# A change to a kernel

A Trainium2 kernel in Tile for eight cores. Each change is traced through the code before it is run; then its result is given, and at the end why.

## The inputs

From the reference program:

~~~python
kernel_name = 'mk_xattn_seq_d2_seqx_r8_a01c1d'
~~~

The reference program's inputs, by name, type and shape, before any split over the cores:

~~~text
x: bfloat16 [2, 512, 128]
ctx_768: bfloat16 [2, 154, 96]
L0_xattn_Wq: bfloat16 [128, 128]
L0_xattn_bq: bfloat16 [128]
L0_xattn_Wk: bfloat16 [96, 128]
L0_xattn_bk: bfloat16 [128]
L0_xattn_Wv: bfloat16 [96, 128]
L0_xattn_bv: bfloat16 [128]
L0_xattn_Wo: bfloat16 [128, 128]
L0_xattn_bo: bfloat16 [128]
L0_xattn_ln_g: bfloat16 [128]
L0_xattn_ln_b: bfloat16 [128]
L0_xattn_W1: bfloat16 [128, 512]
L0_xattn_b1: bfloat16 [512]
L0_xattn_W2: bfloat16 [512, 128]
L0_xattn_b2: bfloat16 [128]
L1_xattn_Wq1: bfloat16 [128, 1024]
L1_xattn_Wk1: bfloat16 [128, 1024]
L1_xattn_Wv1: bfloat16 [128, 1024]
L1_xattn_Wo1: bfloat16 [1024, 128]
L1_xattn_bo1: bfloat16 [128]
L1_xattn_Wq2: bfloat16 [128, 1024]
L1_xattn_Wk2: bfloat16 [96, 1024]
L1_xattn_Wv2: bfloat16 [96, 1024]
L1_xattn_Wo2: bfloat16 [1024, 128]
L1_xattn_bo2: bfloat16 [128]
L1_xattn_Wp: bfloat16 [128, 1024]
L1_xattn_bp: bfloat16 [1024]
L1_xattn_Wf: bfloat16 [512, 128]
L1_xattn_bf: bfloat16 [128]
L1_xattn_g1: bfloat16 [128]
L1_xattn_b1: bfloat16 [128]
L1_xattn_g2: bfloat16 [128]
L1_xattn_b2: bfloat16 [128]
L1_xattn_g3: bfloat16 [128]
L1_xattn_b3: bfloat16 [128]
~~~

## The kernel

This version passes the check below. Parts that the changes do not touch are left out, as marked.

~~~python
import numpy as np
import ml_dtypes
from concourse import mybir
import concourse.bass as bass
AF = mybir.ActivationFunctionType
OP = mybir.AluOpType
BF = mybir.dt.bfloat16
F32 = mybir.dt.float32
P = 128
SAFE_LO, SAFE_HI = 1e-30, 1e30
EXPSET = "natural_log_exp_and_others"
GELUSET = "gelu_and_others"
def input_shard_spec():
    return {
        "x": ("core_a", ("core_b", "hbm"), None),
        "ctx_768": ("core_a", None, None),
        "L1_xattn_Wq1": (None, ("core_a", "core_b", "hbm")),
        "L1_xattn_Wk1": (None, ("core_a", "core_b", "hbm")),
        "L1_xattn_Wq2": (None, ("core_b", "hbm")),
        "L1_xattn_Wk2": (None, ("core_b", "hbm")),
        "L1_xattn_Wv2": (None, ("core_b", "hbm")),
    }
def _consts():
    p = np.arange(P)
    bd = (p[:, None] // 32 == p[None, :] // 32).astype(np.float32)
    h = np.arange(16)
    live = (p[:, None] % 32 < 26)
    m0 = ((p[:, None] // 32 == h[None, :] // 4) & live).astype(np.float32)
    m2 = ((p[:, None] // 32 == h[None, :] % 4) & live).astype(np.float32)
    mj = ((p[:, None] // 8) % 4 == np.arange(4)[None, :]).astype(np.float32)
    hm = (p[:, None] // 8 == h[None, :]).astype(np.float32)
    return np.concatenate([bd, m0, m2, mj, hm], axis=1).astype(ml_dtypes.bfloat16)
def _ind4():
    ind4 = np.zeros((4, 4, P))
    for c in range(4):
        ind4[c, c] = 1
    return ind4.reshape(4, 512).astype(ml_dtypes.bfloat16)
def kernel(tc, ins, outs):
    nc = tc.nc
# ... lines 40 to 49 left out
    with (
        tc.sbuf_pool(name="w", bufs=1) as wp,
        tc.sbuf_pool(name="a", bufs=1) as ap,
        tc.sbuf_pool(name="d", bufs=2) as dp,
        tc.sbuf_pool(name="e", bufs=9) as ep,
        tc.sbuf_pool(name="f", bufs=1) as fp,
        tc.psum_pool(name="pm", bufs=2) as pm,
        tc.psum_pool(name="po", bufs=2) as po,
        tc.psum_pool(name="pss", bufs=2) as pss,
    ):
        def after(inst, first):
            tc.add_manual_dep(inst.ins, first.ins.name,
                              mybir.DependencyInfo(mybir.DependencyClass.NoSync, mybir.DependencyReason.DATA),
                              reason="order")
        def wt(name, shape, src, eng):
            t = wp.tile(shape, BF, name=name)
            last[0] = eng.dma_start(out=t[:], in_=src)
            if eng is nc.gpsimd:
                after(last[0], idi)
            return t
        last = [None]
        def row(src, n=1):
            return src[:].rearrange("(a f) -> a f", a=n)
        zero = wp.tile([P, 8], BF, name="zero")
        seen = wp.tile([P, 2, 8], BF, name="seen")
        nc.vector.memset(zero[:], 0.0)
        zf = wp.tile([P, P], BF, name="zf")
        nc.vector.memset(zf[:], 0.0)
        def fill(t, n, prev):
            for _ in range(n):
                if t.dtype == BF:
                    m = nc.tensor.transpose(t, zf[:], zf[:])
                else:
                    m = nc.tensor.matmul(t, lhsT=zf[:], rhs=zf[:], start=True, stop=True)
                if prev is not None:
                    after(m, prev)
            return m
        seent = pm.tile([P, P], F32, tag="m", name="seenp")
        seenp = seent[0:1, 0:1]
        sni = nc.tensor.matmul(seenp, lhsT=zero[:, 0:1], rhs=zero[:, bass.ds(slot0, 1)], start=True, stop=True)
        ident_t = wp.tile([P, P], BF, name="ident")
        nc.vector.memset(ident_t[:], 0.0)
        vlist = [("bq", L0), ("bv", L0), ("ln_g", L0), ("ln_b", L0),
                 ("g1", L1), ("b1", L1), ("g2", L1), ("b2", L1), ("g3", L1), ("b3", L1)]
        vc = wp.tile([P, len(vlist)], BF, name="vc")
        idi = nc.gpsimd.affine_select(out=ident_t[:], in_=ident_t[:], compare_op=OP.not_equal, fill=1.0, base=0,
                                      pattern=[[-1, P]], channel_multiplier=1)
        ident = ident_t[:]
        mj16 = wp.tile([P, 4, 4], F32, name="mj16")
        nc.vector.memset(mj16[:], 1.0)
        for base, sign in ((0, -1), (7, 1)):
            sel = nc.gpsimd.affine_select(out=mj16[:], in_=mj16[:], compare_op=OP.is_ge, fill=0.0, base=base,
                                          pattern=[[8 * sign, 4], [32 * sign, 4]], channel_multiplier=-sign)
            after(sel, idi)
            idi = sel
        col = {(n, f is L0): i for i, (n, f) in enumerate(vlist)}
        rows = wp.tile([1, 5, P], BF, name="rows")
        rlist = [("bo", L0), ("b2", L0), ("bo1", L1), ("bo2", L1), ("bf", L1)]
        roff = {n: i for i, (n, f) in enumerate(rlist)}
        def vload(n, f, eng):
            i = col[(n, f is L0)]
            last[0] = eng.dma_start(out=vc[:, i:i + 1], in_=f(n)[:].rearrange("(p a) -> p a", a=1))
            if eng is nc.gpsimd:
                after(last[0], idi)
        def rload(n, f, eng):
            last[0] = eng.dma_start(out=rows[:, roff[n], :], in_=row(f(n)))
# ... lines 116 to 151 left out
        rload("bo2", L1, sp)
        vload("g3", L1, sp)
        vload("b3", L1, sp)
        wpp = wt("wpp", [P, 1024], L1("Wp")[:, :], sp)
        bpr = wt("bpr", [4, 2, P], L1("bp").rearrange("(a c f) -> c a f", a=2, c=4), sp)
        wf = wt("wf", [P, 4, P], L1("Wf").rearrange("(c p) f -> p c f", p=P), sp)
# ... lines 158 to 163 left out
        ones = wp.tile([1, P], BF, name="ones")
        onesc = wp.tile([P, 1], BF, name="onesc")
        nc.vector.memset(onesc[:], 1.0)
        nc.vector.memset(ones[:], 1.0)
        eps = wp.tile([P, 1], F32, name="eps")
        nc.vector.memset(eps[:], 1e-5)
        mhalf = wp.tile([P, 1], F32, name="mhalf")
        nc.vector.memset(mhalf[:], -0.5)
        v0m = ap.tile([P, 16, 9], BF, name="v0m")
        v0l = ap.tile([P, 16, 9], BF, name="v0l")
        vo = ap.tile([P, 16, 65], BF, name="vo")
        ctxT = ap.tile([96, 160], BF, name="ctxT")
        KM, KL, VM, VL, XW = 0, 512, 640, 900, 965
        xco = ap.tile([P, XW], BF, name="xco")
# ... lines 178 to 184 left out
        def misc(shape, dt=F32, nm="m"):
            return pm.tile(shape, dt, tag="m", name=nm)
        def rowbias(ps, n, start, stop):
            nc.tensor.matmul(ps, lhsT=ones[:, 0:ps.shape[0]], rhs=rows[:, roff[n], :], start=start, stop=stop)
        def c_(n, l0=False):
            i = col[(n, l0)]
            return vc[:, i:i + 1]
        nc.vector.tensor_copy(seen[:, 0, 0:1], zero[:, bass.ds(slotv, 1)])
        after(nc.gpsimd.tensor_copy(seen[:, 1, 0:1], zero[:, bass.ds(slotp, 1)]), gpl)
        fill(seent[:], 6, sni)
        tcx = misc([96, 2, 80], BF, nm="tcx")
        for i in range(2):
            tci = nc.tensor.transpose(tcx[:, i, 0:77], cx[:, i, :], ident[0:77, 0:77])
        nc.vector.tensor_copy(ctxT[:, 0:154].rearrange("p (a b) -> p a b", a=2), tcx[:, :, 0:77])
        tx = misc([P, P], BF, nm="tx")
        fill(tx[:], 3, tci)
        txi = nc.tensor.transpose(tx[:], x0[:], ident)
        xT = ap.tile([P, P], BF, name="xT")
        xti = nc.vector.tensor_copy(xT[:], tx[:])
        ctxl4 = ap.tile([96, 4, 32], BF, name="ctxl4")
        ctxL = ctxl4[:].rearrange("p a b -> p (a b)")
        qps = pss.tile([P, P], F32, tag="s", name="qps")
        kpl = po.tile([P, P], F32, tag="o", name="kpl")
        kpm = [po.tile([P, P], F32, tag="o", name="kpm"), pss.tile([P, P], F32, tag="s", name="kpm")]
        fill(kpm[0][:], 1, txi)
        kpi = txi
        for t, rhs in ((kpm[0], ctxT[:, 0:128]), (kpm[1], ctxT[:, 0:128]), (kpl, ctxT[:, 128:160].unsqueeze(1).broadcast_to([96, 4, 32]))):
            mm = nc.tensor.matmul(t[:], lhsT=wk0[:], rhs=rhs, start=True, stop=True)
            after(mm, kpi)
            kpi = mm
        fi = fill(qps[:], 1, kpi)
        qpi = nc.tensor.matmul(qps[:], lhsT=wq0[:], rhs=xT[:], start=True, stop=True)
        after(qpi, fi)
        mjf = ap.tile([P, 4], F32, name="mjf")
        after(nc.vector.tensor_reduce(mjf[:], mj16[:], axis=mybir.AxisListType.X, op=OP.add), xti)
        kb = [ap.tile([P, n, P], BF, name="kb%d" % i) for i, n in enumerate((2, 1, 1))]
        kbi = nc.vector.tensor_tensor(kb[0][:], kpm[0][:].unsqueeze(1).broadcast_to([P, 2, P]),
                                      mjf[:, 0:2].unsqueeze(2).broadcast_to([P, 2, P]), op=OP.mult)
        prev, kbi = kbi, nc.vector.tensor_scalar(kb[1][:, 0, :], kpm[0][:], scalar1=mjf[:, 2:3], scalar2=None, op0=OP.mult)
        after(kbi, prev)
        nc.scalar.activation(kb[2][:, 0, :], kpm[1][:], AF.Copy, scale=mjf[:, 3:4])
        q0 = ap.tile([P, P], BF, name="q0")
        nc.scalar.activation(q0[:], qps[:], AF.Identity, bias=c_("bq", True))
        k0l = ap.tile([P, P], BF, name="k0l")
        k0l4 = ap.tile([P, 4, P], BF, name="k0l4")
        kli = nc.vector.tensor_tensor(k0l[:], kpl[:], bd, op=OP.mult)
        after(kli, kbi)
        kli = nc.vector.tensor_tensor(k0l4[:], k0l[:].unsqueeze(1).broadcast_to([P, 4, P]),
                                      mj.unsqueeze(2).broadcast_to([P, 4, P]), op=OP.mult)
        sc0 = float(8 ** -0.5)
        el = ap.tile([P, 512], BF, name="el")
        e0 = ap.tile([P, 4, 512], BF, name="e0")
        vps = misc([P, 2, P], nm="vps")
        fi = fill(vps[:, 0, :], 6, qpi)
        def scores0(gq, js, prev):
            s = pss.tile([P, 2, 4, P], F32, tag="s", name="s")
            for i, j in enumerate(js):
                for u in range(2):
                    g = gq * 2 + u
                    lhsT = kb[max(j - 1, 0)][32 * g:32 * g + 32, j if j < 2 else 0, :]
                    s0i = nc.tensor.matmul(s[:, u, i, :], lhsT=lhsT, rhs=q0[32 * g:32 * g + 32, :],
                                           start=True, stop=True, tile_position=(32 * g, 0))
                    after(s0i, prev)
            n = len(js)
            exp0(e0[:, 2 * gq:2 * gq + 2, P * js[0]:P * (js[0] + n)], s[:, :, 0:n, :].rearrange("p u b f -> p u (b f)"))
            return s0i
        def exp0(dst, src):
            ei = nc.scalar.activation(dst, src, AF.Exp, scale=sc0)
            after(ei, tables["last"])
            tables["last"] = ei
        s0i = scores0(0, (2, 3), scores0(0, (0, 1), fi))
        sl = po.tile([P, 4, P], F32, tag="o", name="sl")
        s0i = fill(sl[:, 0, :], 5, s0i)
        for j in range(4):
            sli = nc.tensor.matmul(sl[:, j, :], lhsT=k0l4[:, j, :], rhs=q0[:], start=True, stop=True)
# ... lines 260 to 267 left out
        nc.vector.tensor_tensor(v0l[:, :, 0:8], vps[:, 1, :].rearrange("p (h d) -> p h d", h=16),
                                m0.unsqueeze(2).broadcast_to([P, 16, 8]), op=OP.mult)
        k2 = ap.tile([P, 2, 160], BF, name="k2")
        t = misc([P, 2, 160], nm="k2ps")
# ... lines 272 to 276 left out
        v2p = [nc.tensor.matmul(t[:, 0], lhsT=ctxT[:, 0:128], rhs=wv2[:], start=True, stop=True),
               nc.tensor.matmul(t[:, 1], lhsT=ctxL, rhs=wv2[:], start=True, stop=True)]
        acts = [nc.scalar.copy(vmo[:, :, 0:64], t[:, 0])]
        for j in range(4):
            js = slice(32 * j, 32 * j + 32)
            acts.append(nc.scalar.copy(vlo[js, 0:64], t[js, 1, j, :]))
        wT = ap.tile([P, 4, P], BF, name="wT")
        def wturn(a, ws, pe=None, dve=None):
            t = misc([P, 2, P], BF, nm="wTp")
            for i, w in enumerate(ws):
                tr = nc.tensor.transpose(t[:, i, :], w, ident)
                if pe is not None:
                    after(tr, pe)
            ev = (nc.vector.tensor_copy if dve is not None else nc.scalar.copy)(wT[:, a:a + 2, :], t[:])
            if dve is None:
                acts.append(ev)
            if dve is not None:
                after(ev, dve)
            return tr
        wk1g = wp.tile([P, P], BF, name="wk1g")
        wki = nc.gpsimd.tensor_scalar(wk1g[:], wk1[:], scalar1=c_("g1"), scalar2=None, op0=OP.mult)
        after(wki, gpl)
        w1g = wp.tile([P, 512], BF, name="w1g")
        nc.gpsimd.tensor_scalar(w1g[:], w1[:], scalar1=c_("ln_g", True), scalar2=None, op0=OP.mult)
        for a in acts:
            after(a, tables["last"])
            tables["last"] = a
        identf = wp.tile([P, P], F32, name="identf")
        after(nc.vector.tensor_copy(identf[:], ident), kli)
        o0 = po.tile([P, 16, 9], F32, tag="o", name="o0")
        fill(o0[:].rearrange("p a b -> p (a b)")[:, 0:P], 7, k2i)
        terms = [(e0, h, h) for h in range(8)] + [(el, j, slice(j, 16, 4)) for j in range(4)] + [(e0, h, h) for h in range(8, 16)]
        o0i = None
        for n, (t, k, h) in enumerate(terms):
            prev = o0i
            lhsT = el[:, k * P:(k + 1) * P] if t is el else e0[:, k // 4, (k % 4) * P:(k % 4 + 1) * P]
            o0i = nc.tensor.matmul(o0[:, h, :], lhsT=lhsT, rhs=(v0l if t is el else v0m)[:, h, :],
                                   start=(n == 0), stop=(n == len(terms) - 1), skip_group_check=True)
            if prev is not None:
                after(o0i, prev)
            if n == 11:
                after(v2p[0], o0i)
                after(v2p[1], v2p[0])
                o0i = v2p[1]
        rall = ap.tile([P, 48, 1], F32, name="rall")
        r0 = rall[:, 0:16]
        nc.vector.reciprocal(r0, o0[:, :, 8:9])
        a0 = ap.tile([P, P], BF, name="a0")
        nc.vector.tensor_tensor(a0[:].rearrange("p (h d) -> p h d", h=16), o0[:, :, 0:8],
                                r0.broadcast_to([P, 16, 8]), op=OP.mult)
        hpst = [pss.tile([P, 8, P], F32, tag="s", name="hps") for _ in range(2)]
        hbi = o0i
        for hps, ks in zip(hpst, ((0, 1), (1, 4))):
            hb = [nc.tensor.matmul(hps[:, 0:ks[1] - ks[0], :], lhsT=b1r[:], rhs=ind4[:, P * ks[0]:P * ks[1]], start=True, stop=False,
                                   skip_group_check=True)]
            for k in range(*ks):
                hb.append(nc.tensor.matmul(hps[:, k - ks[0], :], lhsT=w1[:, k * P:(k + 1) * P], rhs=c_("ln_b", True).broadcast_to([P, P]),
                                           start=False, stop=False, skip_group_check=True))
            if ks[0] == 0:
# ... lines 336 to 344 left out
        aT = ap.tile([P, P], BF, name="aT")
        ati = nc.vector.tensor_scalar(aT[:], ta[:], scalar1=c_("bv", True), scalar2=None, op0=OP.add)
        ops = po.tile([P, P], F32, tag="o", name="ops")
        rbi = nc.tensor.matmul(ops[:], lhsT=ones[:], rhs=rows[:, roff["bo"], :], start=True, stop=False)
# ... lines 349 to 351 left out
        dve_last, zti = [None], [None]
        hti, mvi, hni, tpi = [None], [None], [None], [None]
        def layernorm_T(src, gname, bname, l0, tag, then_gelu, keep=None, mid=None, tp=None, z=None, hold=None, root=None):
            st = dp.tile([P, 6], F32, name="st", tag="st")
            mv = dp.tile([P, 2], F32, name="mv", tag="mv")
            nc.vector.bn_stats(st[:], src)
            mvi[0] = nc.vector.bn_aggr(mv[:], st[:])
            lv = dp.tile([P, 1], F32, name="lv", tag="lv")
            rs = dp.tile([P, 1], F32, name="rs", tag="rs")
            if root is not None:
                dve_last[0] = nc.vector.tensor_scalar(lv[:], mv[:, 1:2], scalar1=1e-5, scalar2=None, op0=OP.add)
                root.tensor_tensor(rs[:], lv[:], mhalf[:], op=OP.pow)
            else:
                ln = nc.scalar.activation(lv[:], mv[:, 1:2], AF.Ln, bias=eps[:])
                ex = nc.scalar.activation(rs[:], lv[:], AF.Exp, scale=-0.5)
            if tables and root is None:
                after(ln, tables["last"])
                tables["last"] = ex
                if then_gelu:
                    tables["last"] = nc.scalar.preload_act_table_set(GELUSET)
                    after(tables["last"], ex)
            if keep is not None:
                kpi_ = nc.vector.tensor_copy(keep, src)
                after(kpi_, mvi[0] if root is None else dve_last[0])
                src = keep
                dve_last[0] = kpi_
            if mid is not None:
                mid()
            hn = dp.tile([P, P], BF, name="hn", tag="hn")
            if hold is not None:
                hold = dve_last[0]
            hni[0] = nc.vector.tensor_scalar(hn[:], src, scalar1=mv[:, 0:1], scalar2=rs[:], op0=OP.subtract, op1=OP.mult)
            if hold is not None:
                after(hni[0], hold)
            if tp is None:
                tp = misc([P, P], BF, nm="tp")
            tpi[0] = nc.tensor.transpose(tp[:], hn[:], ident)
            if z is not None:
                zti[0] = nc.vector.tensor_copy(z, tp[:])
                if gname is None:
                    hti[0] = zti[0]
                    return None
            hT = ap.tile([P, P], BF, name="hT" + tag)
            hti[0] = nc.vector.tensor_scalar(hT[:], tp[:], scalar1=c_(gname, l0), scalar2=c_(bname, l0),
                                             op0=OP.mult, op1=OP.add)
            return hT
        fps = po.tile([P, P], F32, tag="o", name="fps")
        xo = ap.tile([P, P], F32, name="xo")
        def residual0():
            after(nc.vector.tensor_tensor(xo[:], ops[:], x0[:], op=OP.add), mvi[0])
        mps = []
        for u in range(2):
            t = misc([P, P], nm="mps")
            mpi = nc.tensor.matmul(t[:], lhsT=wT[64 * u:64 * u + 64, 0, :], rhs=wT[64 * u:64 * u + 64, 1, :],
                                   start=True, stop=True, tile_position=(64 * u, 0))
            after(mpi, opi)
            mps.append(t)
        for m in hb:
            after(m, mpi)
            mpi = m
        fi = fill(hpst[0][:, 4, :], 1, mpi)
        mpi = nc.tensor.matmul(fps[:], lhsT=ones[:], rhs=rows[:, roff["b2"], :], start=True, stop=False)
        after(mpi, fi)
        fill(hpst[0][:, 4, :], 5, mpi)
        zT0 = ap.tile([P, P], BF, name="zT0")
        layernorm_T(ops[:], None, None, True, "0", True, None, residual0, None, zT0[:])
        mo = ap.tile([P, 2 * P], BF, name="mo")
        for u in range(2):
            after(nc.vector.tensor_copy(mo[:, u * P:(u + 1) * P], mps[u][:]), mvi[0])
        mall = ap.tile([P, 8, 2 * P], BF, name="mall")
        with tc.collective(replica_groups=groups, shared_outs=[mall[:]], sems=1) as cc:
            (recv,) = cc.sems
            cc.remote_dma_broadcast_einops(mall[:], mo[:], remote_sem=recv, repeat="R p f -> S p R f")
            cc.wait_inc(recv, 16, acquire=[mall[:]])
        after(nc.tensor.matmul(fps[:], lhsT=identf[:], rhs=xo[:], start=False, stop=False), tpi[0])
        tp1 = misc([P, P], BF, nm="tp")
        hg = ap.tile([P, 4, P], BF, name="hg")
        for k in range(4):
            hmm = nc.tensor.matmul(hpst[k > 0][:, k - (k > 0), :], lhsT=w1g[:, k * P:(k + 1) * P], rhs=zT0[:], start=False,
                                   stop=(k in (0, 3)), skip_group_check=True)
        for a, b in ((0, 1), (1, 3), (3, 4)):
            gl = nc.scalar.activation(hg[:, a:b, :], hpst[a > 0][:, a - (a > 0):b - (a > 0), :], AF.Gelu)
            after(gl, tables["last"])
            tables["last"] = gl
        tables["last"] = nc.scalar.preload_act_table_set(EXPSET)
        after(tables["last"], gl)
        fill(tp1[:], 5, hmm)
        for c in range(4):
            f4 = nc.tensor.matmul(fps[:], lhsT=hg[:, c, :], rhs=w2[:, c, :], start=False, stop=(c == 3))
        x1 = ap.tile([P, P], F32, name="x1")
        fill(tp1[:], 18, f4)
        zT = ap.tile([P, P], BF, name="zT")
        xnT = layernorm_T(fps[:], "g1", "b1", False, "1", False, x1[:], None, tp1, zT[:], root=nc.gpsimd)
        gT = ap.tile([P, 16, P], BF, name="gT")
        gmm = [None]
        def dchain(inst):
            if dve_last[0] is not None:
                after(inst, dve_last[0])
            dve_last[0] = inst
        def gproj(g):
            t = pm.tile([P, 4, P], F32, tag="m", name="gps") if g % 2 == 0 else po.tile([P, 4, P], F32, tag="o", name="gps")
            if g == 0:
                fill(t[:, 0, :], 5, tpi[0])
            for i in range(4):
                h = 4 * g + i
                gmm[0] = nc.tensor.matmul(t[:, i, :], lhsT=mall[:, h // 2, (h % 2) * P:(h % 2 + 1) * P], rhs=xnT[:],
                                          start=True, stop=True)
                after(gmm[0], smm[0])
            dchain(nc.vector.tensor_copy(gT[:, 4 * g:4 * g + 4, :], t[:]))
        def vproj(b):
            t = pm.tile([P, 8, 64], F32, tag="m", name="vp") if b == 0 else po.tile([P, 8, 64], F32, tag="o", name="vp")
            vpi = nc.tensor.matmul(t[:], lhsT=xnT[:], rhs=wv1[:, 512 * b:512 * b + 512], start=True, stop=True)
            after(vpi, gmm[0])
            smm[0] = vpi
            if b == 0:
                nc.scalar.copy(vo[:, 0:8, 0:64], t[:])
            else:
                dchain(nc.vector.tensor_copy(vo[:, 8:16, 0:64], t[:]))
        smm = [tpi[0]]
        dve_last[0] = hti[0]
        gproj(0)
        vproj(0)
        gproj(1)
        vproj(1)
        wpg = wp.tile([P, 1024], BF, name="wpg")
        dchain(nc.vector.tensor_scalar(wpg[:], wpp[:], scalar1=c_("g3"), scalar2=None, op0=OP.mult))
        xall = ap.tile([P, 8, P], BF, name="xall")
        va = [ap.tile([P, 8, 260], BF, name="va%d" % g) for g in range(4)]
        xka = ap.tile([P, 8, VM], BF, name="xka")
        xva = ap.tile([P, 8, XW - VM], BF, name="xva")
        own = [vo[:, 4 * g:4 * g + 4, :].rearrange("p a d -> p (a d)") for g in range(4)]
        xg = ap.tile([P, 8, P], BF, name="xg")
        cg = ap.tile([96, 8, 160], BF, name="cg")
        moves = [(xall, zT[:])] + list(zip(va, own)) + [(xka, xco[:, 0:VM]), (xva, xco[:, VM:XW]), (xg, x0[:]), (cg, ctxT[:])]
        vx = [ap.tile([P, 4, 260], BF, name="vx%d" % g) for g in range(4)]
        def take(g):
            dchain(nc.vector.tensor_copy(vx[g][:], va[g][:, bass.ds(slotv, 4), :]))
        cct = tc.collective(replica_groups=groups, shared_outs=[m[0][:] for m in moves], sems=len(moves) - 1)
        cc = cct.__enter__()
        def send(k):
            cc.remote_dma_broadcast_einops(moves[k][0][:], moves[k][1], remote_sem=cc.sems[min(k, 7)], repeat="R p f -> S p R f")
        def recv_(k):
            cc.wait_inc(cc.sems[k], 16, acquire=[moves[k][0][:]])
        send(0)
        recv_(0)
        for k in range(1, 5):
            send(k)
        recv_(1)
        def xslot(c):
            return xall[:, bass.ds(slot0 + c, 1), :].rearrange("p a f -> p (a f)")
        on = ap.tile([P, 16, 64], BF, name="on")
        oT = ap.tile([P, 8, P], BF, name="oT")
        def vslot(c, g, i):
            return vx[g][:, c, 65 * i:65 * i + 65]
        pe_last = [None]
        def chain(inst):
            if pe_last[0] is not None:
                after(inst, pe_last[0])
            pe_last[0] = inst
        def achain(inst):
            after(inst, tables["last"])
            tables["last"] = inst
        def norm(ops_, g, base, on, late=None):
            r = rall[:, base + 4 * g:base + 4 * g + 4]
            dchain(nc.vector.reciprocal(r, ops_[:, :, 64:65]))
            if late is not None:
                late.append((ops_, r, g))
                return
            dchain(nc.vector.tensor_tensor(on[:, 4 * g:4 * g + 4, :], ops_[:, :, 0:64], r.broadcast_to([P, 4, 64]), op=OP.mult))
        def turn(g, on, oT, tag="m", n=0):
            t = {"m": pm, "s": pss, "o": po}[tag].tile([P, 2, P], BF, tag=tag, name="oTp") if isinstance(tag, str) else tag
            if n:
                pe_last[0] = fill(t[:, 0, :], n, pe_last[0])
            for i in range(2):
                chain(nc.tensor.transpose(t[:, i, :], on[:, 4 * g + 2 * i:4 * g + 2 * i + 2, :].rearrange("p a d -> p (a d)"), ident))
            return oT[:, 2 * g:2 * g + 2, :], t[:]
        def evac(d, s, eng):
            if eng == "d":
                dchain(nc.vector.tensor_copy(d, s))
            else:
                achain(nc.scalar.copy(d, s))
        def proj(g, oT, wo, y):
            for i in range(2):
                k = 2 * g + i
                chain(nc.tensor.matmul(y, lhsT=oT[:, k, :], rhs=wo[:, k, :], start=False, stop=(k == 7)))
        cells = [(g, c) for g in range(4) for c in range(4)]
        groups_ = [cells[0:1]] + [cells[k:k + 2] for k in range(1, 15, 2)] + [cells[15:16]]
        es = {}
        def scores(k):
            n = len(groups_[k])
            s = pss.tile([P, 2, 512], F32, tag="s", name="s")
            if k == 0:
                fill(s[:, 0, 0:P], 2, smm[0])
            for u, (g, c) in enumerate(groups_[k]):
                smm[0] = nc.tensor.matmul(s[:, u, :], lhsT=xslot(c), rhs=gT[:, 4 * g:4 * g + 4, :].rearrange("p a b -> p (a b)"),
                                          start=True, stop=True)
                if pe_last[0] is not None:
                    chain(smm[0])
            e = ep.tile([P, 2, 512], BF, tag="e", name="e")
            tables["last"] = nc.scalar.activation(e[:, 0:n, :], s[:, 0:n, :], AF.Exp, scale=0.125)
            for u, cell in enumerate(groups_[k]):
                es[cell] = e[:, u, :]
        scores(0)
        scores(1)
        gproj(2)
        scores(2)
        take(0)
        gproj(3)
        scores(3)
        recv_(2)
        take(1)
        for u in range(2):
            t = pm.tile([P, 2, 160], F32, tag="m", name="kk") if u else po.tile([P, 2, 160], F32, tag="o", name="kk")
            sl_ = slice(64 * u, 64 * u + 64)
            for i in range(2):
                mm = nc.tensor.matmul(t[:, i, :], lhsT=wT[sl_, 2 + i, :], rhs=k2[sl_, i, :], start=True, stop=True,
                                      tile_position=(64 * u, 0))
                after(mm, smm[0])
            for lo, hi, n in ((KM, KL, P), (KL, VM, 32)):
                off = 0 if n == P else P
                dst = xco[:, lo:hi].rearrange("p (i u s) -> p u i s", i=2, u=2)[:, u]
                dchain(nc.vector.tensor_copy(dst, t[:, :, off:off + n]))
        send(5)
        recv_(3)
        recv_(4)
        for k in (6, 7, 8):
            send(k)
        recv_(5)
        recv_(6)
        cc.wait_inc(cc.sems[7], 32, acquire=[xg[:], cg[:]])
        cct.__exit__(None, None, None)
        v2m = ap.tile([P, 4, 260], BF, name="v2m")
        kxm = [ap.tile([P, 512], BF, name="kxm%d" % c) for c in range(4)]
        kxl = ap.tile([P, 4, P], BF, name="kxl")
        v2l = [ap.tile([P, 2, 260], BF, name="v2l%d" % c) for c in range(2)]
        def kcopy(c, base, eng):
            return eng.tensor_copy(kxm[c][:], xka[:, bass.ds(base + c, 1), KM:KL].rearrange("p a f -> p (a f)"))
        for c in (2, 3):
            kcopy(c, slotp, nc.gpsimd)
        for c in range(2):
            v2i = nc.gpsimd.tensor_tensor(v2l[c][:].rearrange("p c (j d) -> p c j d", d=65),
                                          xva[:, bass.ds(slotp + 2 * c, 2), VL - VM:XW - VM].unsqueeze(2).broadcast_to([P, 2, 4, 65]),
                                          m2[:, 0:4].unsqueeze(1).unsqueeze(3).broadcast_to([P, 2, 4, 65]), op=OP.mult)
        okall = ap.tile([P, 8], F32, name="okall")
        after(nc.gpsimd.memset(okall[:], 0.0), v2i)
        y1 = None
        ogs = {}
        def norm_late():
            for o_, r_, g in late:
                dchain(nc.vector.tensor_tensor(on[:, 4 * g:4 * g + 4, :], o_[:, :, 0:64], r_.broadcast_to([P, 4, 64]), op=OP.mult))
        late = []
        def attend(*qs, **kw):
            for q in qs:
                g, c = cells[q]
                if c == 0:
                    ogs[g] = (pss if g == 3 else po).tile([P, 4, 65], F32, tag="s" if g == 3 else "o", name="og")
                og = ogs[g]
                for i in range(4):
                    chain(nc.tensor.matmul(og[:, i, :], lhsT=es[cells[q]][:, i * P:(i + 1) * P], rhs=vslot(c, g, i),
                                           start=(c == 0 and i == 0), stop=(c == 3 and i == 3), skip_group_check=True))
                if c == 3:
                    norm(og, g, 16, on, late if kw else None)
        scores(4)
        attend(0, 1, 2)
        scores(5)
        attend(3)
        take(2)
        attend(4)
        scores(6)
        attend(5, 6)
        scores(7)
        attend(7, late=True)
        take(3)
        norm_late()
        attend(8)
        scores(8)
        attend(9, 10)
        t0 = turn(0, on, oT)
        attend(11)
        attend(12, 13, 14)
        evac(*t0, "a")
        attend(15)
        t1 = turn(1, on, oT, "s")
        evac(*t1, "a")
        y1 = misc([P, P], nm="y1")
        chain(nc.tensor.matmul(y1[:], lhsT=identf[:], rhs=x1[:], start=True, stop=False))
        t2 = turn(2, on, oT, "o")
        evac(*t2, "a")
        proj(0, oT, wo1, y1[:])
        t3 = turn(3, on, oT)
        evac(*t3, "d")
        proj(1, oT, wo1, y1[:])
        proj(2, oT, wo1, y1[:])
        chain(nc.tensor.matmul(y1[:], lhsT=ones[:], rhs=rows[:, roff["bo1"], :], start=False, stop=False))
        proj(3, oT, wo1, y1[:])
        x2 = ap.tile([P, P], F32, name="x2")
        y2 = misc([P, P], nm="y2")
        sl2 = po.tile([P, 4, P], F32, tag="o", name="sl2")
        fill(sl2[:, 0, :], 10, pe_last[0])
        def residual2():
            chain(nc.tensor.matmul(y2[:], lhsT=ones[:], rhs=rows[:, roff["bo2"], :], start=True, stop=False))
            chain(nc.tensor.matmul(y2[:], lhsT=identf[:], rhs=x2[:], start=False, stop=False))
            fill(sl2[:, 0, :], 5, pe_last[0])
            dchain(nc.vector.tensor_copy(kxl[:], xka[:, bass.ds(slotv, 4), KL:VM]))
            dchain(kcopy(0, slotv, nc.vector))
        x2T = layernorm_T(y1[:], "g2", "b2", False, "2", False, x2[:], residual2, None, None, True)
        kc = kcopy(1, slotv, nc.vector)
        after(kc, hni[0])
        after(hti[0], kc)
        dve_last[0] = hti[0]
        dchain(nc.vector.tensor_copy(v2m[:], xva[:, bass.ds(slotv, 4), 0:VL - VM]))
        on2 = ap.tile([P, 16, 64], BF, name="on2")
        oT2 = ap.tile([P, 8, P], BF, name="oT2")
        el2 = ap.tile([P, 3, P], BF, name="el2")
        e2 = []
        fill(sl2[:, 0, :], 5, tpi[0])
        for g in range(3):
            nc.tensor.matmul(sl2[:, g, :], lhsT=kxl[:, g, :], rhs=x2T[:], start=True, stop=True)
        tables["last"] = nc.scalar.activation(el2[:], sl2[:, 0:3, :], AF.Exp, scale=0.125)
        s = pss.tile([P, 8, P], F32, tag="s", name="s2")
# ... lines 672 to 674 left out
        e = ep.tile([P, 5, P], BF, tag="e", name="e2")
        tables["last"] = nc.scalar.activation(e[:], s[:, 3:8, :], AF.Exp, scale=0.125)
        e2.append(e[:, 1:5, :])
        els = [el2[:, 0, :], el2[:, 1, :], el2[:, 2, :], e[:, 0, :]]
        def cross_scores(g):
            s = (pss, pss, po, pm)[g].tile([P, 4, P], F32, tag="ssom"[g], name="s2")
            for i in range(4):
                mm = nc.tensor.matmul(s[:, i, :], lhsT=kxm[g][:, i * P:i * P + P], rhs=x2T[:], start=True, stop=True)
                chain(mm)
            e = ep.tile([P, 4, P], BF, tag="e", name="e2")
            tables["last"] = nc.scalar.activation(e[:], s[:], AF.Exp, scale=0.125)
            e2.append(e[:])
        late.clear()
        def cross_unit(g, t=None):
            og = (pss, po)[g % 2].tile([P, 4, 65], F32, tag="so"[g % 2], name="og2")
            chain(nc.tensor.matmul(og[:], lhsT=els[g], rhs=v2l[g // 2][:, g % 2, :].rearrange("p (h d) -> p h d", d=65),
                                   start=True, stop=False, skip_group_check=True))
            if t is not None:
                pe_last[0] = fill(t, 2, pe_last[0])
            for i in range(4):
                chain(nc.tensor.matmul(og[:, i, :], lhsT=e2[g][:, i, :], rhs=v2m[:, g, 65 * i:65 * i + 65],
                                       start=False, stop=(i == 3), skip_group_check=True))
            norm(og, g, 32, on2, late if g > 1 else None)
        cross_scores(1)
        cross_scores(2)
# ... lines 700 to 704 left out
        def gbias(t, base, lo, hi):
            hst.append((t, base, lo, hi))
            chain(nc.tensor.matmul(t, lhsT=bpr[:, base // 4, :], rhs=ind4[:, P * lo:P * hi], start=True, stop=False))
            for c in range(lo, hi):
                k = base + c
                chain(nc.tensor.matmul(t[:, c - lo, :], lhsT=wpp[:, k * P:(k + 1) * P], rhs=c_("b3").broadcast_to([P, P]),
                                       start=False, stop=False))
        hgt = [pss.tile([P, 8, P], F32, tag="s", name="hgt")]
        cross_unit(3, hgt[0][:, 4, :])
        for o_, r_, g in late:
            dchain(nc.vector.tensor_tensor(on2[:, 4 * g:4 * g + 4, :], o_[:, :, 0:64], r_.broadcast_to([P, 4, 64]), op=OP.mult))
        evac(*turn(0, on2, oT2), "a")
        evac(*turn(1, on2, oT2, "o"), "a")
        gbias(hgt[0][:, 0:1, :], 4, 0, 1)
        pe_last[0] = fill(hgt[0][:, 4, :], 2, pe_last[0])
        evac(*turn(2, on2, oT2), "a")
        proj(0, oT2, wo2, y2[:])
        evac(*turn(3, on2, oT2, "s"), "d")
        proj(1, oT2, wo2, y2[:])
        pe_last[0] = fill(hgt[0][:, 4, :], 2, pe_last[0])
        proj(2, oT2, wo2, y2[:])
        proj(3, oT2, wo2, y2[:])
        x3 = ap.tile([P, P], F32, name="x3")
        hgt.append(pss.tile([P, 8, P], F32, tag="s", name="hgt"))
        hat = [po.tile([P, 4, P], F32, tag="o", name="hat") for _ in range(2)]
# ... lines 730 to 732 left out
        zT3 = ap.tile([P, P], BF, name="zT3")
        layernorm_T(y2[:], None, None, False, "3", True, x3[:], None, None, zT3[:])
        ok = ap.tile([P, 48], F32, name="ok")
        ok2 = ap.tile([P, 48], F32, name="ok2")
        okp = ap.tile([P, 1], F32, name="okp")
        rf = rall[:].rearrange("p a b -> p (a b)")
        nc.gpsimd.tensor_scalar(ok[:], rf, scalar1=SAFE_LO, scalar2=None, op0=OP.is_ge)
        nc.gpsimd.tensor_scalar(ok2[:], rf, scalar1=SAFE_HI, scalar2=None, op0=OP.is_le)
        nc.gpsimd.tensor_tensor(ok2[:], ok2[:], ok[:], op=OP.mult)
        okr = nc.vector.tensor_reduce(okp[:], ok2[:], axis=mybir.AxisListType.X, op=OP.min)
        after(okr, mvi[0])
# ... lines 744 to 747 left out
        gg = ap.tile([P, 4, P], BF, name="gg")
        ag = ap.tile([P, 4, P], BF, name="ag")
        okb = ap.tile([P, 8], BF, name="okb")
        nc.gpsimd.tensor_copy(okb[:], okall[:])
        okps = misc([1, 8], nm="okps")
        okm_ = nc.tensor.matmul(okps[:], lhsT=onesc[:], rhs=okb[:], start=True, stop=True)
        after(okm_, tpi[0])
        y3 = [misc([64, P], nm="y3"), misc([64, P], nm="y3")]
        x3h = ap.tile([P, 2, P], BF, name="x3h")
        after(nc.vector.tensor_copy(x3h[:, 0, :], x3[:]), hti[0])
        x3i = nc.vector.tensor_tensor(x3h[:, 1, :], x3[:], x3h[:, 0, :], op=OP.subtract)
        for t, base, lo, hi in hst:
            for c in range(lo, hi):
                k = base + c
                hmm = nc.tensor.matmul(t[:, c - lo, :], lhsT=wpg[:, k * P:(k + 1) * P], rhs=zT3[:], start=False, stop=(c == hi - 1))
                after(hmm, okm_)
                okm_ = hmm
# ... lines 765 to 772 left out
        oki = ap.tile([1, 8], mybir.dt.int32, name="oki")
        okm = ap.tile([1, 1], mybir.dt.int32, name="okm")
# ... lines 775 to 777 left out
        for a, b, gt in ((0, 1, hst[0][0]), (1, 3, hst[1][0]), (3, 4, hst[3][0])):
            gl = nc.scalar.activation(gg[:, a:b, :], gt, AF.Gelu)
            after(gl, tables["last"])
            tables["last"] = gl
            agi = nc.vector.tensor_tensor(ag[:, a:b, :], hat[0][:, a:b, :], gg[:, a:b, :], op=OP.mult)
            for e in range(2):
                for c in range(a, b):
# ... lines 785 to 787 left out
        xf = ap.tile([64, 2 * P], BF, name="xf")
        nc.scalar.copy(xf[:, 0:P], y3[0][:])
        nc.scalar.copy(xf[:, P:2 * P], y3[1][:])
        every = ap.tile([64, 8, 2 * P], BF, name="every")
        halves = (slice(0, 32), slice(32, 64))
# ... lines 793 to 800 left out
        def fallback():
            ds = bass.ds
            X = mybir.AxisListType.X
            def ft(shape, name, dt=BF):
                return fp.tile(shape, dt, tag=name, name=name)
            def transposed(src, name, rows_=P, cols=P):
                t = misc([cols, rows_], BF, nm="ftp")
                nc.tensor.transpose(t[:], src, ident)
                o = ft([cols, rows_], name)
                nc.vector.tensor_copy(o[:], t[:])
                return o
            def mm_sb(lhsT, rhs, m, n, name):
                t = misc([m, n], nm="fmm")
                nc.tensor.matmul(t[:], lhsT=lhsT, rhs=rhs, start=True, stop=True)
                o = ft([m, n], name)
                nc.vector.tensor_copy(o[:], t[:])
                return o
            def attend(qT, kT, scale, dst, vals, d):
                n = kT.shape[-1]
# ... lines 820 to 825 left out
                nc.vector.tensor_reduce(mx[:], s[:], axis=X, op=OP.max)
                nc.vector.tensor_scalar(nm[:], mx[:], scalar1=-scale, scalar2=None, op0=OP.mult)
                p = ft([P, n], "fp%d" % n)
                nc.scalar.activation(p[:], s[:], AF.Exp, bias=nm[:], scale=scale, accum_out=sm[:])
                nc.vector.reciprocal(rc[:], sm[:])
                parts = [transposed(p[:, a:min(a + P, n)], "fpT%d" % (a + n), cols=min(P, n - a)) for a in range(0, n, P)]
                o = po.tile([P, d], F32, tag="o", name="fo")
                for i, (pt, v) in enumerate(zip(parts, vals)):
                    nc.tensor.matmul(o[:], lhsT=pt[:], rhs=v, start=(i == 0), stop=(i == len(vals) - 1))
                nc.vector.tensor_scalar(dst, o[:], scalar1=rc[:], scalar2=None, op0=OP.mult)
            def out_proj(onat, w, bias, res, name):
                y = po.tile([P, P], F32, tag="o", name="fy")
                rowbias(y[:], bias, True, False)
                for k in range(8):
                    oT_ = transposed(onat[:, k * P:(k + 1) * P], "foT")
                    nc.tensor.matmul(y[:], lhsT=oT_[:], rhs=w[:, k, :], start=False, stop=(k == 7))
                o = ft([P, P], name, F32)
                nc.vector.tensor_tensor(o[:], y[:], res, op=OP.add)
                return o
            tables.clear()
            x1g = ap.tile([P, 8, P], F32, name="x1g")
            xng = ap.tile([P, 8, P], BF, name="xng")
            zng = ap.tile([P, 8, P], BF, name="zng")
            fout = ap.tile([P, 8, P], BF, name="fout")
            with tc.For_i(0, 8, 1) as i:
# ... lines 851 to 857 left out
                qT = ft([P, P], "fqT")
                nc.vector.tensor_scalar(qT[:], t[:], scalar1=c_("bq", True), scalar2=None, op0=OP.add)
                kT = mm_sb(wk0[:], cT[:, 0:154], P, 154, "fkT")
                vM = mm_sb(cT[:, 0:128], wv0[:], P, P, "fvM")
                vL = mm_sb(cT[:, 128:154], wv0[:], 26, P, "fvL")
                an = ft([P, P], "fan")
                with tc.For_i(0, 16, 1) as h:
                    qm = ft([P, P], "fqm")
                    nc.vector.tensor_tensor(qm[:], qT[:], hm[:, ds(h, 1)].broadcast_to([P, P]), op=OP.mult)
                    oh = ft([P, 8], "foh")
                    vh = ft([P, 8], "fvh")
# ... lines 869 to 875 left out
                aT_ = ft([P, P], "faT")
                nc.vector.tensor_scalar(aT_[:], t[:], scalar1=c_("bv", True), scalar2=None, op0=OP.add)
                ops_ = po.tile([P, P], F32, tag="o", name="fops")
                rowbias(ops_[:], "bo", True, False)
# ... lines 880 to 883 left out
                hp = pss.tile([P, 4, P], F32, tag="s", name="fhp")
# ... lines 885 to 889 left out
                f_ = po.tile([P, P], F32, tag="o", name="ff")
# ... lines 891 to 901 left out
            with tc.For_i(0, 8, 4) as b0:
# ... lines 903 to 906 left out
                with tc.For_i(0, 4, 1) as j:
# ... lines 908 to 913 left out
                    with tc.For_i(0, 16, 1) as h:
                        whs = ft([P, 64], "fwh")
                        mh = ft([P, P], "fmh")
                        nc.vector.tensor_copy(whs[:], wv1[:, ds(h * 64, 64)])
                        nc.vector.tensor_copy(mh[:], mall[:].rearrange("p r f -> p (r f)")[:, ds(h * P, P)])
                        qT = mm_sb(mh[:], xq[:], P, P, "fqh")
                        vs = [mm_sb(xb[:, c, :], whs[:], P, 64, "fvh%d" % c) for c in range(4)]
# ... lines 921 to 940 left out
                    xb3 = out_proj(onat, wo2, "bo2", xb2[:], "fx3")
                    xq = layernorm_T(xb3[:], "g3", "b3", False, "f", True)
                    hh = []
                    for base in (4, 0):
                        t = pss.tile([P, 4, P], F32, tag="s", name="fhp")
                        nc.tensor.matmul(t[:].rearrange("p a b -> p (a b)"), lhsT=bpr[:, base // 4, :], rhs=ind4[:], start=True, stop=False)
                        for c in range(4):
                            k = base + c
                            nc.tensor.matmul(t[:, c, :], lhsT=wpp[:, k * P:(k + 1) * P], rhs=xq[:], start=False, stop=(c == 3))
                        hh.append(t)
                    gg_ = ft([P, 4, P], "fhg")
                    nc.scalar.activation(gg_[:], hh[0][:], AF.Gelu)
                    ag_ = ft([P, 4, P], "fag")
                    nc.vector.tensor_tensor(ag_[:], hh[1][:], gg_[:], op=OP.mult)
                    y = po.tile([P, P], F32, tag="o", name="fy3")
                    rowbias(y[:], "bf", True, False)
# ... lines 957 to 965 left out
~~~

## The check

Each version is built for the chip and then run in the instruction-level simulator with its race detector on. The run must end, and the outputs must be finite and agree with the reference within bounds. A version can fail by a data race, a semaphore race, a deadlock, NaN or inf, wrong values, a read of memory that it has not written, or a refusal by the build. The simulator fills memory that was never written with NaN and refuses most reads of bytes that still belong to an earlier tile. Tile gives a tile its slot at its first write; tiles of one tag take their slots in the order in which the code first writes them, while other ready work may be reordered; a deadlock over slots is found when the kernel is built.

## Change 1, to the kernel above

~~~diff
--- before.py
+++ after.py
@@ -449,19 +449,24 @@
                 after(inst, dve_last[0])
             dve_last[0] = inst
         def gproj(g):
-            t = pm.tile([P, 4, P], F32, tag="m", name="gps") if g % 2 == 0 else po.tile([P, 4, P], F32, tag="o", name="gps")
+            ts = [(pm if g % 2 == 0 else po).tile([P, 4, P], F32, tag="m" if g % 2 == 0 else "o", name="gps")]
             if g == 0:
-                fill(t[:, 0, :], 5, tpi[0])
+                ts.append(po.tile([P, 2, P], F32, tag="o", name="gps"))
+                fill(ts[0][:, 0, :], 5, tpi[0])
+            n = 4 // len(ts)
             for i in range(4):
                 h = 4 * g + i
-                gmm[0] = nc.tensor.matmul(t[:, i, :], lhsT=mall[:, h // 2, (h % 2) * P:(h % 2 + 1) * P], rhs=xnT[:],
+                gmm[0] = nc.tensor.matmul(ts[i // n][:, i % n, :], lhsT=mall[:, h // 2, (h % 2) * P:(h % 2 + 1) * P], rhs=xnT[:],
                                           start=True, stop=True)
                 after(gmm[0], smm[0])
-            dchain(nc.vector.tensor_copy(gT[:, 4 * g:4 * g + 4, :], t[:]))
+            dchain(nc.vector.tensor_copy(gT[:, 4 * g:4 * g + n, :], ts[0][:, 0:n, :]))
+            if g == 0:
+                nc.scalar.copy(gT[:, 2:4, :], ts[1][:])
         def vproj(b):
             t = pm.tile([P, 8, 64], F32, tag="m", name="vp") if b == 0 else po.tile([P, 8, 64], F32, tag="o", name="vp")
             vpi = nc.tensor.matmul(t[:], lhsT=xnT[:], rhs=wv1[:, 512 * b:512 * b + 512], start=True, stop=True)
             after(vpi, gmm[0])
+            after(vpi, smm[0])
             smm[0] = vpi
             if b == 0:
                 nc.scalar.copy(vo[:, 0:8, 0:64], t[:])
@@ -472,9 +477,6 @@
         gproj(0)
         vproj(0)
         gproj(1)
-        vproj(1)
-        wpg = wp.tile([P, 1024], BF, name="wpg")
-        dchain(nc.vector.tensor_scalar(wpg[:], wpp[:], scalar1=c_("g3"), scalar2=None, op0=OP.mult))
         xall = ap.tile([P, 8, P], BF, name="xall")
         va = [ap.tile([P, 8, 260], BF, name="va%d" % g) for g in range(4)]
         xka = ap.tile([P, 8, VM], BF, name="xka")
@@ -541,18 +543,25 @@
             n = len(groups_[k])
             s = pss.tile([P, 2, 512], F32, tag="s", name="s")
             if k == 0:
-                fill(s[:, 0, 0:P], 2, smm[0])
+                smm[0] = fill(s[:, 0, 0:P], 3, gmm[0])
+            prev = smm[0]
             for u, (g, c) in enumerate(groups_[k]):
                 smm[0] = nc.tensor.matmul(s[:, u, :], lhsT=xslot(c), rhs=gT[:, 4 * g:4 * g + 4, :].rearrange("p a b -> p (a b)"),
                                           start=True, stop=True)
                 if pe_last[0] is not None:
                     chain(smm[0])
+                else:
+                    after(smm[0], prev)
+                    prev = smm[0]
             e = ep.tile([P, 2, 512], BF, tag="e", name="e")
             tables["last"] = nc.scalar.activation(e[:, 0:n, :], s[:, 0:n, :], AF.Exp, scale=0.125)
             for u, cell in enumerate(groups_[k]):
                 es[cell] = e[:, u, :]
         scores(0)
         scores(1)
+        vproj(1)
+        wpg = wp.tile([P, 1024], BF, name="wpg")
+        dchain(nc.vector.tensor_scalar(wpg[:], wpp[:], scalar1=c_("g3"), scalar2=None, op0=OP.mult))
         gproj(2)
         scores(2)
         take(0)
~~~

### Trace

1. The hunks in order.
 - `gproj`: for g == 0 the output is split over two PSUM tiles. `ts[0]` has tag "m" in `pm`, and `ts[1]` is `[P, 2, P]` F32 with tag "o" in `po`. Evacuation is one vector copy of `n` heads and, for g == 0, one `nc.scalar.copy` into `gT[:, 2:4, :]`.
 - `vproj`: one more edge, `after(vpi, smm[0])`.
 - Setup: `vproj(1)`, `wpg` and its `tensor_scalar` leave their place ahead of `xall`.
 - `scores`: three fills instead of two, ordered behind `gmm[0]`, with result in `smm[0]`. Score matmuls are chained through `prev`.
 - After `scores(1)`: `vproj(1)` and `wpg` reappear, ahead of `gproj(2)`.

2. `gproj(0)` indices. `len(ts)` is 2, so `n = 2`. The trips i = 0, 1 write `ts[0][:, 0]` and `[:, 1]`; i = 2, 3 write `ts[1][:, 0]` and `[:, 1]`. For g = 1, 2, 3 the list has one tile and `n = 4`, so i = 3 writes `ts[0][:, 3]`. The vector copy covers `gT[:, 0:2]` for g = 0 and `gT[:, 4g:4g+4]` otherwise. The scalar copy fills `gT[:, 2:4]`. All 16 heads are written once, and `scores(0)`, reading `gT[:, 0:4]`, gets RAW edges to both writers.

3. Are the new operands legal? A `[P, 2, P]` F32 tile is 1 KiB per partition, inside one 2 KiB bank. ScalarE may read PSUM and write SBUF. The two readers, vector and scalar, read different tiles, hence different banks. The scalar copy has no table edge, but the Trainium skill says copy is a filler present in every activation set. Legal.

4. PSUM space and slot order. Tag "m" keeps 2 slots of one bank, tag "o" 2 of one bank, tag "s" 2 of two banks (`[P, 8, P]` F32 is 4 KiB): 2 + 2 + 4 = 8 banks, unchanged. Tag "o" first writes now run: gps second half, gps for g = 1, vp for b = 1, gps for g = 3. The third needs the first or the second released; the first's release waits only for the scalar copy, which waits only for two matmuls. Does the scalar copy sit behind something that needs the third slot? The activations of `scores(0)` need `gT[:, 0:4]` and `xall`, and neither depends on `vproj(1)` through a slot. No cycle is found there.

5. PE ordering edges. `gproj(0)` matmuls go after `tpi[0]`. `vproj(0)` goes after `gmm[0]`, and `smm[0]` becomes that matmul. `gproj(1)` goes after it. In `scores(0)` the fills go after `gmm[0]`, the last matmul of `gproj(1)`, and `smm[0]` is the last fill. `pe_last[0]` is `None` until `attend`, so the `else` branch orders the score matmul after `prev`. `scores(1)` holds two cells, c = 1 and 2, chained one behind the other. `vproj(1)` then goes after `gmm[0]` and the last score matmul. `gproj(2)` goes after `vproj(1)`. Every edge points backward in the code, so this closes.

6. The moved `vproj(1)`: who reads what it writes? Its evacuation is `dchain(nc.vector.tensor_copy(vo[:, 8:16, 0:64], t[:]))`. The readers of `vo` are set up by `own = [vo[:, 4 * g:4 * g + 4, :].rearrange("p a d -> p (a d)") for g in range(4)]` and enter `moves` as entries 1 to 4. Entry 3 is heads 8 to 11, and entry 4 is heads 12 to 15.

7. Where are those sent? The code reads `send(0)`, `recv_(0)`, then `for k in range(1, 5): send(k)`, then `recv_(1)`. Trip k = 1 sends `vo[:, 0:4]`, and k = 2 sends `vo[:, 4:8]`; both were written by `vproj(0)`. Trip k = 3 sends `vo[:, 8:12]` and k = 4 sends `vo[:, 12:16]`. `scores(0)`, `scores(1)` and the new place of `vproj(1)` come after this loop.

8. Can the dependency tracker still put the copy first? It orders accesses by the order in which the code creates them: a read recorded ahead of a write is a WAR, so the vector copy waits for sends 3 and 4 to have read. Before the change the same pair was a RAW. No manual edge reverses this; `dchain` only binds the copy behind earlier vector work. The sends are not deferred to `cct.__exit__`, since the code uses received data of `recv_(0)` in `scores(0)` long before it. So on every schedule sends 3 and 4 read columns 0:64 of heads 8 to 15 ahead of their values.

9. What lies in those bytes? `vo` is `[P, 16, 65]` with name "vo", in a `bufs=1` pool, allocated once. The printed writers are the `vproj(0)` copy into `vo[:, 0:8, 0:64]`, and the late one. Column 64 must be filled as the softmax denominator somewhere in the left-out lines 178 to 184; whether that fill covers only the column or the whole tile is not printed. If only the column, 8 × 64 values per partition were never written at the send and hold the simulator's NaN. If the whole tile, the sent values are a constant and the result is finite but wrong.

10. Consequence. `va[2]` and `va[3]` receive those bytes on every core; `take(2)` and `take(3)` copy them to `vx`; `attend` multiplies them for g = 2 and 3, and `on` carries them to `y1` and the output. The late copy into `vo` is never sent again. Could `fallback` hide it? The `ok` test runs on `rall` long after the unwritten bytes have been read, so it cannot undo that read.

11. Remaining place: `wpg`. Its first printed reader is the `hst` loop near the end, so the later write still precedes it. `c_("g3")` and `wpp` are unchanged. Sound.

12. Weighing. The split of `gproj(0)`, the slots and the PE edges hold up. The moved `vproj(1)` leaves sends 3 and 4 reading half of `vo` ahead of its only producer, certain on every schedule and ordered, hence no race. The forecast is a read of never-written memory at those sends; NaN reported further on is the next likeliest form, and plain wrong values follow if an unprinted line filled the whole tile.

Verdict before the run: it reads memory that it has not written, or goes out of bounds (chance of passing: 3 in 100).

### Result

The version read memory that it had not written, or went out of bounds.

~~~text
concourse.bass_interp.WorkerFailure: Worker process crashed during simulation: 1 (exit code 1), 2 (exit code 1), 3 (exit code 1), 5 (exit code 1), 6 (exit code 1), 7 (exit code 1), 8 (exit code 1)
Worker 1 raised RuntimeError: Attempt to read data for sbuf tensor vo_212 (id: 41) accessed memory that's partially uninitialized
(The other workers' errors are in this exception's `raised`, and on stderr.)
~~~

## Trying a fix

Steps 7 to 9 found this: worker 1's sbuf tensor vo_212 is `vo`, read by sends 3 and 4 before `vproj(1)` fills heads 8 to 15. Those sends must follow the moved `vproj(1)`; moving them keeps the scores-first order that the change introduced.

~~~diff
--- before.py
+++ after.py
@@ -497,5 +497,5 @@
         send(0)
         recv_(0)
-        for k in range(1, 5):
+        for k in range(1, 3):
             send(k)
         recv_(1)
@@ -561,4 +561,6 @@
         scores(1)
         vproj(1)
+        for k in (3, 4):
+            send(k)
         wpg = wp.tile([P, 1024], BF, name="wpg")
         dchain(nc.vector.tensor_scalar(wpg[:], wpp[:], scalar1=c_("g3"), scalar2=None, op0=OP.mult))
~~~

Sends 3 and 4 now carry a dependency on the vector copy of `vproj(1)`, while their receives still come later. Each of the nine moves is sent once, with unchanged semaphores, counts and space. The new cross-core wait runs through `scores(1)`, which needs only move 0, so no cycle appears. The split `gproj(0)` and the PSUM slot order remain the chief places for a hidden second fault. Chance of passing: 87 in 100.

The patched version passed the check.

The run confirms that sends 3 and 4 placed after `vproj(1)` suffice, and that the split `gproj(0)` and the slot order pass with them; no hunk was tested alone, and the patched version was not run on a chip. The patch cures the fault and keeps the change whole. It places those two sends behind the score matmuls of `scores(0)` and `scores(1)`, since `vproj(1)` is ordered after the last of them. By the code, putting the `vproj(1)` call back ahead of the send loop would also mend it, but by itself would no longer hold its matmul behind those score matmuls.

## Why change 1 failed

The deciding rule comes from the language: dependencies follow the order in which accesses are traced, so an earlier-traced read gets no edge from a later write; the write waits for the read. Before the change, the early `vproj(1)` call stood ahead of the send loop and protected these reads.

By the code, a chip would send stale SBUF bytes as values for heads 8 to 15 and compute wrong attention; not run.

The trace in hindsight. Steps 6 to 9 decided it, above all step 8, whose account of dependency tracking is borne out. Step 9 left open what the left-out lines fill; "partially uninitialized" settles that the whole tile was not filled. The checks of the split `gproj(0)`, the slots and the PE edges are supported by the patched version, which keeps all three and passed. No second fault showed.

To carry over. When a producing call is moved later in Tile code, list every read of its output traced between its old and new place, sends through a list such as `moves` included; either move the readers that need the new values behind it too, or leave the call ahead of them.
